# A change to a kernel

A Trainium2 kernel in raw Bass. Each change is traced through the code before it is run; then its result is given, and at the end why.

## The inputs

From the reference program:

~~~python
kernel_name = 'mk_xattn_ffn_d1_seqx_r4_129f37'
~~~

The reference program's inputs, by name, type and shape:

~~~text
x: float32 [4, 512, 512]
ctx_1024: float32 [4, 512, 256]
L0_xattn_Wq: float32 [128, 256]
L0_xattn_bq: float32 [128]
L0_xattn_Wk: float32 [128, 256]
L0_xattn_bk: float32 [128]
L0_ffn_gate_cp: float32 [8134]
L0_ffn_up_cp: float32 [8134]
L0_ffn_down_cp: float32 [8134]
~~~

## The kernel

This version passes the check below.

~~~python
import numpy as np
import concourse.bass as bass
from concourse import mybir
from contextlib import ExitStack
BF16 = mybir.dt.np(mybir.dt.bfloat16)
B, TOK, HID, CTX, DK, INTER = 4, 512, 512, 256, 128, 2048
NCTRL = int(INTER * HID / 128.9)
STEP = (NCTRL - 1) / (INTER * HID - 1)
PERIOD = 1 / STEP
P = 128
NT = HID // P
CLS = 4
MT = INTER // P
G_NODES = 4 * CLS + 1
G_FN = 2 * G_NODES
G_K = 3 * G_FN
WIN = 4
D_NODES = 16
D_FN = 2 * D_NODES
D_CELLS = WIN * (D_NODES - 1)
LAG = 3
CHUNKS = 3 * 4
HALF = 64
WIDTH = PERIOD / 4
S2, S3 = 256.0, 2048.0
EPS = 1e-5
def hermite(u):
    return 2 * u**3 - 3 * u**2 + 1, u**3 - 2 * u**2 + u, 3 * u**2 - 2 * u**3, u**3 - u**2
def basis_at(pos, nodes):
    c = np.clip(np.searchsorted(nodes, pos, side="right") - 1, 0, len(nodes) - 2)
    width = nodes[c + 1] - nodes[c]
    out = np.zeros((len(pos), 2 * len(nodes)))
    for k, h in enumerate(hermite((pos - nodes[c]) / width)):
        out[np.arange(len(pos)), 2 * c + k] = h * (width / WIDTH if k % 2 else 1)
    return out, c
def node_taps(t):
    k = np.floor(t).astype(np.int64)
    f = t - k
    value = 0.5 * np.stack([-f + 2 * f**2 - f**3, 2 - 5 * f**2 + 3 * f**3, f + 4 * f**2 - 3 * f**3, f**3 - f**2], -1)
    slope = 0.5 * np.stack([4 * f - 1 - 3 * f**2, 9 * f**2 - 10 * f, 1 + 8 * f - 9 * f**2, 3 * f**2 - 2 * f], -1)
    return control(k[..., None] + np.arange(-1, 3)), np.stack([value, slope * (WIDTH * STEP)], -2)
def control(k):
    return np.clip(k, 0, NCTRL - 1)
def cell_residual(pos, left, right, knot):
    inside = (knot > left) & (knot < right)
    knot = np.where(inside, knot, right)
    width = right - left
    _, _, value, slope = hermite((pos - left) / width)
    x, e = np.maximum(pos - knot, 0) * STEP, (right - knot) * STEP
    r2 = x**2 - (value * e**2 + slope * 2 * e * width * STEP)
    r3 = x**3 - (value * e**3 + slope * 3 * e**2 * width * STEP)
    return np.where(inside, r2, 0) * S2, np.where(inside, r3, 0) * S3
def gate_layout():
    start = np.arange(INTER) * HID * STEP
    first = PERIOD * (1 - (start - np.floor(start)))
    for offset in np.arange(-4.7, 0, 0.1):
        turn = (first - offset) % PERIOD
        order = np.sort(turn)
        edge = np.array([0] + [order[a * HID - 1:a * HID + 1].mean() for a in range(1, CLS)])
        nodes = np.append((offset + np.arange(4)[:, None] * PERIOD + edge).ravel(), offset + 4 * PERIOD)
        cell = np.searchsorted(nodes, np.arange(HID), side="right") - 1
        if nodes[-1] >= HID - 1 and (np.bincount(cell % CLS) == P).all():
            break
    else:
        raise ValueError("no layout with equal classes")
    cls = np.searchsorted(edge, turn, side="right") - 1
    hidden = np.argsort(cell % CLS, kind="stable")
    rows = np.stack([np.flatnonzero(cls == a) for a in range(CLS)]).reshape(CLS, WIN, P)
    knot = np.rint(start + (offset + turn) * STEP).astype(np.int64)
    return nodes, cell, hidden, rows, knot, start
def constants():
    nodes, cell, hidden, rows, knot, start = gate_layout()
    c, at = {}, {}
    tiles = rows.transpose(1, 0, 2).reshape(MT, P)
    idx, coef = node_taps(start[tiles.T][:, :, None] + nodes * STEP)
    at["g_node"] = idx.reshape(P, MT * G_NODES, 4)
    c["g_coef"] = coef.reshape(P, MT * G_NODES * 8).astype(np.float32)
    u = basis_at(hidden.astype(float), nodes)[0].reshape(CLS, P, G_FN)
    c["g_basis"] = np.tile(u.transpose(1, 0, 2)[:, :, None], (1, 1, 3, 1)).reshape(P, CLS * G_K).astype(np.float32)
    lo = (np.arange(G_K) // G_FN) == 1
    c["g_low"] = np.where(lo, -1.0, 0.0).reshape(G_K, 1).astype(np.float32)
    byclass = rows.reshape(INTER)
    win = np.zeros((32, INTER), np.int64)
    win[:8] = control(knot[byclass] + np.arange(-2, 6)[:, None])
    at["g_win"] = win
    jump = {2: np.array([0.5, -1, 0, 1, -0.5]), 3: np.array([0.5, -2, 3, -2, 0.5])}
    pick = np.zeros((32, CLS, 2, P))
    r2, r3 = np.zeros((P, INTER)), np.zeros((P, INTER))
    for a in range(CLS):
        h = hidden[a * P:(a + 1) * P]
        for n in range(4):
            pick[n:n + 5, a, 0, cell[h] // CLS == n] = jump[2][:, None] / S2
            pick[n:n + 5, a, 1, cell[h] // CLS == n] = jump[3][:, None] / S3
        i = rows[a].ravel()
        place = ((knot[i] + (cell[h] // CLS)[:, None]) - start[i]) * PERIOD
        left, right = nodes[cell[h]][:, None], nodes[cell[h] + 1][:, None]
        r2[:, a * HID:(a + 1) * HID], r3[:, a * HID:(a + 1) * HID] = cell_residual(h[:, None], left, right, place)
    c["g_pick"] = np.tile(pick.reshape(32, CLS * 2 * P), (4, 1)).astype(BF16)
    c["g_winlow"] = np.where(np.arange(P) // 32 % 2 == 1, -1.0, 0.0).reshape(P, 1).astype(np.float32)
    c["g_r2"], c["g_r3"] = r2.astype(np.float16), r3.astype(np.float16)
    window = tiles.reshape(WIN, CLS * P)
    dn = np.stack([np.linspace(w.min(), w.max(), D_NODES) for w in window])
    t = hidden.reshape(NT, P).T[:, None, :, None] * (INTER * STEP) + dn[:, None] * STEP
    idx, coef = node_taps(t)
    at["d_node"] = idx.reshape(P, NT * WIN * D_NODES, 4)
    c["d_coef"] = coef.reshape(P, NT * WIN * D_NODES * 8).astype(np.float32)
    basis, spread = np.zeros((P, MT, D_FN)), np.zeros((HALF, MT, P))
    left, right = dn[:, :-1].ravel(), dn[:, 1:].ravel()
    row0 = hidden * (INTER * STEP)
    kd = np.floor(row0 + right[:, None] * STEP).astype(np.int64)
    at["d_knot"] = np.zeros((2, HALF, 5, HID), np.int64)
    at["d_knot"][:, :D_CELLS] = control(kd[:, None] + np.arange(-2, 3)[:, None])
    place = (kd - row0) * PERIOD
    r2, r3 = np.zeros((P, MT, HID)), np.zeros((P, MT, HID))
    for m in range(MT):
        basis[:, m], k = basis_at(tiles[m].astype(float), dn[m // CLS])
        k = k + (m // CLS) * (D_NODES - 1)
        spread[k, m, np.arange(P)] = 0.5 / S2
        r2[:, m], r3[:, m] = cell_residual(tiles[m][:, None], left[k][:, None], right[k][:, None], place[k])
    c["d_basis"] = basis.reshape(P, MT * D_FN).astype(np.float32)
    c["d_spread"] = np.tile(spread.reshape(HALF, INTER), (2, 1)).astype(BF16)
    c["d_r2"], c["d_r3"] = (r.reshape(P, 4, 4 * HID).transpose(1, 0, 2).astype(np.float16) for r in (r2, r3))
    c["d_low"] = np.where(np.arange(P) // D_FN == 1, -1.0, 0.0).reshape(P, 1).astype(np.float32)
    c["ident"] = np.eye(P, dtype=np.float32)
    return c, at, hidden, tiles
def xattn_spline_ffn_kernel(nc: bass.Bass, d, out: bass.AP):
    f32, f32r, bf16, fp16 = mybir.dt.float32, mybir.dt.float32r, mybir.dt.bfloat16, mybir.dt.float16
    ALU, ACT, AX = mybir.AluOpType, mybir.ActivationFunctionType, mybir.AxisListType
    ctx = ExitStack()
    with ctx:
        def sb(name, shape, dt, stack=ctx):
            return stack.enter_context(nc.sbuf_tensor(name, shape, dt))
        def sem(name):
            return ctx.enter_context(nc.semaphore(name))
        wqk = sb("wqk", [P, 2, CTX // P, DK], f32)
        bqk = sb("bqk", [DK, 2], f32)
        ident = sb("ident", [P, P], f32)
        g_basis = sb("g_basis", [P, CLS, G_K], f32)
        g_low = sb("g_low", [G_K, 1], f32)
        d_low = sb("d_low", [P, 1], f32)
        g_winlow = sb("g_winlow", [P, 1], f32)
        neghalf = sb("neghalf", [P, NT], f32)
        eps = sb("eps", [P, NT], f32)
        ones = sb("ones", [P, 1, 1], f32)
        gu_r = [sb(f"{n}_r", [P, CLS, WIN * P], f32r) for n in ("gate", "up")]
        gu_v = [sb(f"{n}_v", [G_K, MT, P], f32r) for n in ("gate", "up")]
        d_v = sb("d_v", [P, WIN, HID], f32r)
        d_u = sb("d_u", [P, MT, 4, D_FN], f32r)
        ctxT = sb("ctxT", [P, CTX // P, TOK], f32)
        qk = sb("qk", [P, 2, TOK], f32)
        x = sb("x", [P, NT, HID], f32)
        xT = sb("xT", [P, NT, TOK], f32)
        xh = sb("xh", [P, NT, TOK], f32r)
        xl = sb("xl", [P, NT, TOK], f32r)
        prob = sb("prob", [P, NT, TOK], f32)
        ph = sb("ph", [P, NT, TOK], f32r)
        pl = sb("pl", [P, NT, TOK], f32r)
        nmax = sb("nmax", [P, NT], f32)
        rsum = sb("rsum", [P, NT], f32)
        rinv = sb("rinv", [P, NT], f32)
        bst1, bst2 = sb("bst1", [P, NT, 6], f32), sb("bst2", [P, NT, 6], f32)
        mv1, mv2 = sb("mv1", [P, NT, 2], f32), sb("mv2", [P, NT, 2], f32)
        ve1, ve2 = sb("ve1", [P, NT], f32), sb("ve2", [P, NT], f32)
        rstd1, rstd2 = sb("rstd1", [P, NT], f32), sb("rstd2", [P, NT], f32)
        nmr1 = sb("nmr1", [P, NT], f32)
        xn2, xn2T, xn2r, xm = xT, prob, xh, qk
        prep = ExitStack()
        coef = sb("coef", [P, MT, G_NODES, 2, 4], f32, prep)
        gate_pt, up_pt = (sb(n, [P, MT, G_NODES, 1, 4], f32, prep) for n in ("gate_pt", "up_pt"))
        d_coef = sb("d_coef", [P, WIN, NT * D_NODES, 2, 4], f32, prep)
        down_pt = sb("down_pt", [P, WIN, NT * D_NODES, 1, 4], f32, prep)
        basis_f = sb("basis_f", [P, MT, D_FN], f32, prep)
        sb("pad", [P, MT * HID - MT * G_NODES * 16 - WIN * NT * D_NODES * 12 - MT * D_FN], f32, prep)
        prod = sb("prod", [P, 2, CLS * G_NODES * 8], f32, prep)
        fval = sb("fval", [P, 2, CLS * G_FN], f32, prep)
        stack = sb("stack", [P, 2, NT * P], f32, prep)
        prod2 = sb("prod2", [P, 2, 2, HID], f32, prep)
        work = sb("work", [P, 6144], f32, prep)
        pick = sb("pick", [P, CLS, 2, P], bf16, prep)
        knots = sb("knots", [P, 5, HID], f32, prep)
        spread = sb("spread", [P, MT, P], bf16, prep)
        prep.close()
        d_r = sb("d_r", [P, MT, HID], f32r)
        ih = sb("ih", [P, MT, TOK], f32r)
        xres = sb("xres", [P, NT, HID], f32)
        inter = sb("inter", [P, 3, TOK], f32)
        il = sb("il", [P, 2, TOK], f32r)
        zd = sb("zd", [P, WIN, TOK], f32r)
        zg = zd[0:G_K, WIN - 1, :]
        r2g, r3g = (work[:, n * 1024:(n + 1) * 1024].bitcast(fp16) for n in range(2))
        win = work[:, 2048:4096]
        win_h, win_hl = (work[:, 4096 + n * 1024:5120 + n * 1024].bitcast(bf16) for n in range(2))
        rd = [[work[:, s * 2048 + n * 1024:s * 2048 + (n + 1) * 1024].bitcast(fp16) for n in range(2)] for s in range(3)]
        ja, jb = (win[:, n * HID:(n + 1) * HID] for n in range(2))
        jump = [knots[:, 3 + n, 0:HID // 2].bitcast(bf16) for n in range(2)]
        def chunk(k):
            g, slot = k % 4, k % 2
            if k < 8:
                tiles, fn, copies, low = 4, G_FN, 3, 2
                cf, pt = coef[:, 4 * g:4 * g + 4].rearrange("p m n v t -> p (m n) v t"), (gate_pt, up_pt)[k // 4][:, 4 * g:4 * g + 4].rearrange("p m n v t -> p (m n) v t")
                dst = gu_v[k // 4][:, 4 * g:4 * g + 4].rearrange("p m i -> p (m i)")
            else:
                tiles, fn, copies, low = NT, D_FN, 4, 3
                cf, pt = d_coef[:, g], down_pt[:, g]
                dst = d_v[:, g]
            nodes = tiles * fn // 2
            pr = prod[:, slot, 0:nodes * 8]
            val = fval[:, slot, 0:tiles * fn]
            st = stack[:, slot, 0:tiles * copies * fn]
            return dict(nodes=nodes, low=low, coef=cf, points=pt.broadcast_to([P, nodes, 2, 4]), prod=pr, sums=val, dst=dst,
                        val=val.rearrange("p (m f) -> p m f", m=tiles), copies=copies, width=copies * fn,
                        stack=st, parts=st.rearrange("p (m k f) -> p m k f", m=tiles, k=copies))
        bank = [ctx.enter_context(nc.psum_tensor(f"bank{n}", [P, 512], f32)) for n in range(8)]
        gbank, ubank, obank = bank[0:2], bank[2:4], bank[0:4]
        zgbank, zdbank = bank[4], [bank[5], bank[4], bank[5], bank[4]]
        abank = bank[6:8]
        names = """wqk_in bqk_in ident_in basis_in ctx_in x_in xt_in win_in r_in node_in upnode_in dnode_in dbasis_in knot_in
            rd0_in rd1_in rd2_in out_stored
            consts_set win_hi win_split jump_sums jump_k2 jump_c jump_d jump_hi jump_split res_mm res_mul res_done
            tap_mul tap_sum stack_hi stack_done stack_mm stack_out du_hi du_done
            qk_mm qk_done energy_mm max_done exp_done rinv_done prob_done pT_mm ph_done pl_done
            stats1 mv1_done ve1_done rstd1_done nmr_done xh_done xsplit_done xm_mm xm_scaled x1_added
            stats2 mv2_done ve2_done rstd2_done xn2_done xn2T_mm xn2t_copied xn2r_done
            x1_kept zg_mm zg_hi zg_done g_mm u_mm silu_done mult_done ih_done il_done zd_mm zd_hi zd_done
            out_mm out_added"""
        s = {n: sem(n) for n in names.split()}
        def attention_only(st):
            chunks, residuals = iter(range(CHUNKS + 2)), iter(range(2 * CLS + MT))
            def coefficients(count=1):
                for _ in range(count):
                    k = next(chunks)
                    if k < CHUNKS:
                        st.tap_products(k)
                    if 1 <= k <= CHUNKS:
                        st.tap_sums(k - 1)
                    if k >= 2:
                        st.stack_parts(k - 2)
            def residual(count=1):
                for _ in range(count):
                    r = next(residuals)
                    st.residual(r)
                    if r + 2 < 2 * CLS + MT:
                        st.spread(r + 2)
            st.split_windows()
            st.qk(0)
            st.spread(0)
            st.spread(1)
            st.energy(0, 0)
            st.energy(0, 1)
            st.softmax(0, 0)
            st.softmax(0, 1)
            st.energy(0, 2)
            residual()
            st.energy(0, 3)
            st.softmax(0, 2)
            st.softmax(0, 3)
            coefficients()
            residual()
            st.scale(0)
            for t in range(NT):
                st.prob_t(0, t)
                residual()
                coefficients()
                st.split_prob(0, t)
            st.jump_inputs()
            st.split_x(0)
            st.jumps()
            for t in range(2):
                st.xm(0, t)
                residual()
                coefficients()
            st.stats(0)
            coefficients()
            st.mean_shift(0)
            for t in range(NT):
                st.add_xm(0, t)
                if t + 2 < NT:
                    st.xm(0, t + 2)
                residual()
                coefficients()
                residual()
            st.down_factors()
            for t in range(NT):
                st.norm_t(0, t)
                residual(2)
                if t < 2:
                    coefficients()
        def ffn(st, b, a=None):
            st.project(b)
            if a is not None:
                st.qk(a)
            for m in range(MT):
                st.gate_up(b, m)
                if m >= LAG:
                    st.down_basis(b, m - LAG)
                    if (m - LAG) % CLS == CLS - 1:
                        st.down_split(b, (m - LAG) // CLS)
                if a is not None:
                    if m == 1:
                        st.energy(a, 0)
                        st.energy(a, 1)
                        st.softmax(a, 0)
                        st.softmax(a, 1)
                    if m == 2:
                        st.energy(a, 2)
                        st.energy(a, 3)
                        st.softmax(a, 2)
                        st.softmax(a, 3)
                    if m == 5:
                        st.scale(a)
                    if 8 <= m < 8 + NT:
                        st.prob_t(a, m - 8)
                        st.split_prob(a, m - 8)
            if a is not None:
                st.split_x(a)
            st.down(b, 0, range(MT - LAG))
            for m in range(MT - LAG, MT):
                st.down_basis(b, m)
            st.down_split(b, WIN - 1)
            st.down(b, 0, range(MT - LAG, MT))
            st.down(b, 1, range(MT))
            if a is not None:
                st.stats(a)
            st.down_tail(b, 0)
            if a is not None:
                st.mean_shift(a)
                for t in range(NT):
                    st.xm(a, t)
                    st.add_xm(a, t)
            st.down_tail(b, 1)
            st.down(b, 2, range(MT))
            st.down_tail(b, 2)
            if a is not None:
                for t in range(NT):
                    st.norm_t(a, t)
            st.down(b, 3, range(MT))
            st.down_tail(b, 3)
        def program(eng, st):
            attention_only(st)
            with eng.Fori(0, B - 1) as b:
                ffn(st, b, b + 1)
            ffn(st, B - 1)
        block = ctx.enter_context(nc.Block())
        @block.sync
        def _(sp):
            def load(dst, name, signal):
                sp.dma_start(dst, d[name]).then_inc(s[signal], 16)
            load(wqk[:, 0], "wqT", "wqk_in")
            load(wqk[:, 1], "wkT", "wqk_in")
            sp.dma_start(ctxT[:], d["ctxT"][0]).then_inc(s["ctx_in"], 16)
            load(bqk[:, 0:1], "bq", "bqk_in")
            load(bqk[:, 1:2], "bk", "bqk_in")
            for n, name in enumerate(("g_win", "g_win", "u_win", "u_win")):
                load(win[32 * n:32 * n + 32, :], name, "win_in")
            load(pick[:].rearrange("p a k n -> p (a k n)"), "g_pick", "win_in")
            load(g_winlow[:], "g_winlow", "win_in")
            load(r2g, "g_r2", "r_in")
            load(r3g, "g_r3", "r_in")
            load(coef[:].rearrange("p m n v t -> p (m n v t)"), "g_coef", "node_in")
            load(gate_pt[:].rearrange("p m n v t -> p (m n v t)"), "g_node", "node_in")
            load(ident[:], "ident", "ident_in")
            load(up_pt[:].rearrange("p m n v t -> p (m n v t)"), "u_node", "upnode_in")
            sp.dma_start(xT[:], d["xT"][0]).then_inc(s["xt_in"], 16)
            sp.dma_start(x[:], d["x"][0]).then_inc(s["x_in"], 16)
            load(d_coef[:].rearrange("p m n v t -> p (m n v t)"), "d_coef", "dnode_in")
            load(down_pt[:].rearrange("p m n v t -> p (m n v t)"), "d_node", "dnode_in")
            load(knots[:].rearrange("p w n -> p (w n)"), "d_knot", "knot_in")
            load(spread[:].rearrange("p m n -> p (m n)"), "d_spread", "knot_in")
            load(basis_f[:].rearrange("p m n -> p (m n)"), "d_basis", "dbasis_in")
            load(g_basis[:].rearrange("p a n -> p (a n)"), "g_basis", "basis_in")
            load(g_low[:], "g_low", "basis_in")
            load(d_low[:], "d_low", "basis_in")
            def quarter(slot, q):
                for n in range(2):
                    sp.dma_start(rd[slot][n], d[f"d_r{n + 2}"][q]).then_inc(s[f"rd{slot}_in"], 16)
            sp.wait_ge(s["res_mul"], 4 * CLS)
            quarter(0, 0)
            quarter(2, 2)
            sp.wait_ge(s["jump_split"], 2)
            quarter(1, 1)
            sp.wait_ge(s["res_mul"], 2 * (2 * CLS + 4))
            quarter(0, 3)
            def store(b, t):
                sp.wait_ge(s["out_added"], NT * b + t + 1)
                sp.dma_start(out[bass.ds(b, 1), t].rearrange("a p n -> (a p) n"), xres[:, t]).then_inc(s["out_stored"], 16)
            def fetch(src, b):
                return d[src][bass.ds(b, 1)].rearrange("a p t n -> (a p) t n")
            with sp.Fori(0, B - 1) as b:
                if True:
                    sp.wait_ge(s["qk_mm"], 2 * b + 2)
                    sp.dma_start(ctxT[:], fetch("ctxT", b + 1)).then_inc(s["ctx_in"], 16)
                    sp.wait_ge(s["xn2_done"], NT * (b + 1))
                    sp.wait_ge(s["x1_kept"], b + 1)
                    sp.dma_start(x[:], fetch("x", b + 1)).then_inc(s["x_in"], 16)
                    sp.wait_ge(s["xn2T_mm"], NT * (b + 1))
                    sp.dma_start(xT[:], fetch("xT", b + 1)).then_inc(s["xt_in"], 16)
                for t in range(NT):
                    store(b, t)
            for t in range(NT):
                store(B - 1, t)
            sp.wait_ge(s["out_stored"], 16 * NT * B + 1)
        @block.scalar
        def _(act):
            class Stages:
                def split_windows():
                    act.wait_ge(s["win_in"], 6 * 16)
                    nc.scalar.activation(win_h, win, ACT.Copy).then_inc(s["win_hi"], 1)
                def qk(b):
                    for n in range(2):
                        act.wait_ge(s["qk_mm"], 2 * b + n + 1)
                        if n == 0:
                            act.wait_ge(s["bqk_in"], 2 * 16)
                            if not (isinstance(b, int) and b == 0):
                                act.wait_ge(s["x1_added"], NT * b)
                        nc.scalar.activation(qk_[:, n], abank[n][:], ACT.Identity, bias=bqk[:, n:n + 1]).then_inc(s["qk_done"], 1)
                def stats(b):
                    pass
                def energy(b, t):
                    pass
                def softmax(b, t):
                    act.wait_ge(s["max_done"], NT * b + t + 1)
                    if t == 0 and not (isinstance(b, int) and b == 0):
                        act.wait_ge(s["zg_mm"], b)
                    nc.scalar.activation(prob[:, t], abank[t % 2][:], ACT.Exp, bias=nmax[:, t:t + 1],
                                         accum_out=rsum[:, t:t + 1]).then_inc(s["exp_done"], 1)
                def mean_shift(b):
                    pass
                def scale(b):
                    pass
                def spread(r):
                    pass
                def residual(r):
                    pass
                def prob_t(b, t):
                    pass
                def split_prob(b, t):
                    act.wait_ge(s["pT_mm"], NT * b + t + 1)
                    nc.scalar.activation(ph[:, t], abank[t % 2][:], ACT.Copy).then_inc(s["ph_done"], 1)
                def split_x(b):
                    pass
                def tap_products(k):
                    pass
                def tap_sums(k):
                    c = chunk(k)
                    act.wait_ge(s["tap_sum"], k + 1)
                    if k >= 2:
                        act.wait_ge(s["stack_mm"], k - 1)
                    for n in range(c["low"]):
                        last = nc.scalar.activation(c["parts"][:, :, n].bitcast(f32r), c["val"], ACT.Copy)
                    last.then_inc(s["stack_hi"], 1)
                def stack_parts(k):
                    dst = chunk(k)["dst"]
                    act.wait_ge(s["stack_mm"], k + 1)
                    nc.scalar.activation(dst, bank[4 + k % 2][0:dst.shape[0], :], ACT.Copy).then_inc(s["stack_out"], 1)
                def jump_inputs():
                    act.wait_ge(s["knot_in"], 32)
                    nc.scalar.activation(knots[:, 2], knots[:, 2], ACT.Copy, scale=0.75).then_inc(s["jump_k2"], 1)
                def jumps():
                    for k in range(2):
                        act.wait_ge(s["jump_d"], k + 1)
                        nc.scalar.activation(jump[k], (ja, jb)[k], ACT.Copy).then_inc(s["jump_hi"], 1)
                def down_factors():
                    act.wait_ge(s["dbasis_in"], 16)
                    for k in (0, 1, 3):
                        last = nc.scalar.activation(d_u[:, :, k], basis_f[:], ACT.Copy)
                    last.then_inc(s["du_hi"], 1)
                def xm(b, t):
                    pass
                def add_xm(b, t):
                    act.wait_ge(s["xm_mm"], NT * b + t + 1)
                    if t == 0:
                        act.wait_ge(s["nmr_done"], b + 1)
                    if t >= 2:
                        act.wait_ge(s["x1_added"], NT * b + t - 1)
                    nc.scalar.activation(xm_[:, t % 2], abank[t % 2][:], ACT.Identity, bias=nmr1[:, t:t + 1],
                                         scale=rstd1[:, t:t + 1]).then_inc(s["xm_scaled"], 1)
                def norm_t(b, t):
                    act.wait_ge(s["xn2T_mm"], NT * b + t + 1)
                    nc.scalar.activation(xn2T[:, t], abank[t % 2][:], ACT.Copy).then_inc(s["xn2t_copied"], 1)
                def project(b):
                    act.wait_ge(s["zg_mm"], b + 1)
                    if isinstance(b, int) and b == 0 or not isinstance(b, int):
                        act.wait_ge(s["res_done"], 2 * CLS + MT)
                    nc.scalar.activation(zg, zgbank[0:G_K, :], ACT.Copy).then_inc(s["zg_hi"], 1)
                def gate_up(b, m):
                    act.wait_ge(s["g_mm"], MT * b + m + 1)
                    if m >= 3:
                        act.wait_ge(s["il_done"], MT * b + m - 2)
                    nc.scalar.activation(inter[:, m % 3], gbank[m % 2][:], ACT.Silu).then_inc(s["silu_done"], 1)
                def down_basis(b, m):
                    pass
                def down_split(b, w):
                    act.wait_ge(s["zd_mm"], MT * b + CLS * (w + 1))
                    nc.scalar.activation(zd[:, w], zdbank[w][:], ACT.Copy).then_inc(s["zd_hi"], 1)
                def down(b, t, tiles):
                    pass
                def down_tail(b, t):
                    pass
            qk_, xm_ = qk, xm
            program(act, Stages)
        @block.vector
        def _(dve):
            V = nc.vector
            class Stages:
                def split_windows():
                    V.memset(eps[:], EPS)
                    V.memset(ones[:], 1.0).then_inc(s["out_stored"], 1)
                    V.memset(neghalf[:], -0.5).then_inc(s["consts_set"], 1)
                    dve.wait_ge(s["win_hi"], 1)
                    V.scalar_tensor_tensor(win_hl, win_h, g_winlow[:], win, ALU.mult, ALU.add).then_inc(s["win_split"], 1)
                def qk(b):
                    pass
                def stats(b):
                    dve.wait_ge(s["x_in"], 16 * (b + 1))
                    for t in range(NT):
                        last = V.bn_stats(bst1[:, t], x[:, t])
                    last.then_inc(s["stats1"], 1)
                    dve.wait_ge(s["consts_set"], 1)
                    dve.wait_ge(s["stats1"], b + 1)
                    for t in range(NT):
                        last = V.bn_aggr(mv1[:, t], bst1[:, t])
                    last.then_inc(s["mv1_done"], 1)
                def mean_shift(b):
                    dve.wait_ge(s["rstd1_done"], b + 1)
                    V.scalar_tensor_tensor(nmr1[:], mv1[:, :, 0], -1.0, rstd1[:], ALU.mult, ALU.mult).then_inc(s["nmr_done"], 1)
                def energy(b, t):
                    pass
                def softmax(b, t):
                    dve.wait_ge(s["energy_mm"], NT * b + t + 1)
                    V.tensor_reduce(nmax[:, t:t + 1], abank[t % 2][:], AX.X, ALU.max, negate=True).then_inc(s["max_done"], 1)
                def scale(b):
                    dve.wait_ge(s["exp_done"], NT * (b + 1))
                    V.reciprocal(rinv[:], rsum[:]).then_inc(s["rinv_done"], 1)
                    dve.wait_ge(s["rinv_done"], b + 1)
                    for t in range(NT):
                        V.tensor_scalar(prob[:, t], prob[:, t], rinv[:, t:t + 1], None, ALU.mult).then_inc(s["prob_done"], 1)
                def spread(r):
                    pass
                def residual(r):
                    dve.wait_ge(s["res_mm"], r + 1)
                    if r == 0:
                        dve.wait_ge(s["r_in"], 32)
                    if r >= 2:
                        dve.wait_ge(s["res_done"], r - 1)
                    if r < 2 * CLS:
                        c = slice(r % CLS * HID, (r % CLS + 1) * HID)
                        parts = r2g[:, c], r3g[:, c]
                    else:
                        m = r - 2 * CLS
                        if m % 4 == 0:
                            dve.wait_ge(s[f"rd{m // 4 % 3}_in"], 32 * (m // 12 + 1))
                        parts = (rd[m // 4 % 3][n][:, m % 4 * HID:(m % 4 + 1) * HID] for n in range(2))
                    for k, part in enumerate(parts):
                        V.tensor_tensor(prod2[:, r % 2, k], bank[2 * (r % 2) + k][:], part, ALU.mult).then_inc(s["res_mul"], 1)
                def prob_t(b, t):
                    pass
                def split_prob(b, t):
                    dve.wait_ge(s["ph_done"], NT * b + t + 1)
                    V.tensor_tensor(pl[:, t], abank[t % 2][:], ph[:, t].bitcast(f32), ALU.subtract).then_inc(s["pl_done"], 1)
                def split_x(b):
                    dve.wait_ge(s["xt_in"], 16 * (b + 1))
                    dve.wait_ge(s["u_mm"], MT * b)
                    V.tensor_copy(xh[:], xT[:]).then_inc(s["xh_done"], 1)
                    dve.wait_ge(s["xh_done"], b + 1)
                    V.tensor_tensor(xl[:], xT[:], xh[:].bitcast(f32), ALU.subtract).then_inc(s["xsplit_done"], 1)
                def tap_products(k):
                    pass
                def tap_sums(k):
                    c = chunk(k)
                    dve.wait_ge(s["tap_mul"], k + 1)
                    if k >= 2:
                        dve.wait_ge(s["stack_done"], k - 1)
                    V.tensor_reduce(c["sums"], c["prod"].rearrange("p (n t) -> p n t", t=4), AX.X, ALU.add).then_inc(s["tap_sum"], 1)
                def stack_parts(k):
                    c = chunk(k)
                    dve.wait_ge(s["stack_hi"], k + 1)
                    V.tensor_tensor(c["parts"][:, :, c["low"]].bitcast(f32r), c["val"], c["parts"][:, :, 0], ALU.subtract).then_inc(s["stack_done"], 1)
                def jump_inputs():
                    pass
                def jumps():
                    dve.wait_ge(s["jump_sums"], 4)
                    V.scalar_tensor_tensor(ja, jb, 2.0, ja, ALU.mult, ALU.add).then_inc(s["jump_d"], 1)
                    V.scalar_tensor_tensor(knots[:, 0], knots[:, 1], -4.0, knots[:, 0], ALU.mult, ALU.add).then_inc(s["jump_c"], 1)
                    dve.wait_ge(s["jump_k2"], 1)
                    dve.wait_ge(s["jump_c"], 1)
                    dve.wait_ge(s["jump_d"], 1)
                    V.scalar_tensor_tensor(jb, knots[:, 0], S2 / S3, knots[:, 2], ALU.mult, ALU.add).then_inc(s["jump_d"], 1)
                    for k in range(2):
                        dve.wait_ge(s["jump_hi"], k + 1)
                        V.tensor_tensor(jump[k][HALF:P], (ja, jb)[k][HALF:P], jump[k][HALF:P], ALU.subtract).then_inc(s["jump_split"], 1)
                def down_factors():
                    dve.wait_ge(s["du_hi"], 1)
                    V.tensor_tensor(d_u[:, :, 2], basis_f[:], d_u[:, :, 0].bitcast(f32), ALU.subtract).then_inc(s["du_done"], 1)
                def xm(b, t):
                    pass
                def add_xm(b, t):
                    dve.wait_ge(s["xm_scaled"], NT * b + t + 1)
                    V.tensor_tensor(x[:, t], x[:, t], xm_[:, t % 2], ALU.add).then_inc(s["x1_added"], 1)
                    dve.wait_ge(s["x1_added"], NT * b + t + 1)
                    V.bn_stats(bst2[:, t], x[:, t]).then_inc(s["stats2"], 1)
                    dve.wait_ge(s["consts_set"], 1)
                    dve.wait_ge(s["stats2"], NT * b + t + 1)
                    V.bn_aggr(mv2[:, t], bst2[:, t]).then_inc(s["mv2_done"], 1)
                    if t:
                        normalise(b, t - 1)
                    if t == NT - 1:
                        normalise(b, t)
                def norm_t(b, t):
                    dve.wait_ge(s["xn2t_copied"], NT * b + t + 1)
                    V.tensor_copy(xn2r[:, t], xn2T[:, t]).then_inc(s["xn2r_done"], 1)
                def project(b):
                    dve.wait_ge(s["zg_hi"], b + 1)
                    dve.wait_ge(s["basis_in"], 3 * 16)
                    V.scalar_tensor_tensor(zg, zg.bitcast(f32), g_low[:], zgbank[0:G_K, :], ALU.mult, ALU.add).then_inc(s["zg_done"], 1)
                def gate_up(b, m):
                    dve.wait_ge(s["silu_done"], MT * b + m + 1)
                    dve.wait_ge(s["u_mm"], MT * b + m + 1)
                    V.tensor_tensor(inter[:, m % 3], inter[:, m % 3], ubank[m % 2][:], ALU.mult).then_inc(s["mult_done"], 1)
                    dve.wait_ge(s["mult_done"], MT * b + m + 1)
                    V.tensor_copy(ih[:, m], inter[:, m % 3]).then_inc(s["ih_done"], 1)
                def down_basis(b, m):
                    pass
                def down_split(b, w):
                    dve.wait_ge(s["zd_hi"], WIN * b + w + 1)
                    V.scalar_tensor_tensor(zd[:, w], zd[:, w].bitcast(f32), d_low[:], zdbank[w][:], ALU.mult, ALU.add).then_inc(s["zd_done"], 1)
                def down(b, t, tiles):
                    pass
                def down_tail(b, t):
                    dve.wait_ge(s["out_mm"], NT * b + t + 1)
                    dve.wait_ge(s["x1_kept"], b + 1)
                    V.tensor_tensor(xres[:, t], xres[:, t], obank[t][:], ALU.add).then_inc(s["out_added"], 1)
            def normalise(b, t):
                dve.wait_ge(s["rstd2_done"], NT * b + t + 1)
                V.tensor_scalar(xn2[:, t], x[:, t], mv2[:, t, 0:1], rstd2[:, t:t + 1], ALU.subtract, ALU.mult).then_inc(s["xn2_done"], 1)
            xm_ = xm
            program(dve, Stages)
        @block.gpsimd
        def _(pool):
            G = nc.gpsimd
            class Stages:
                def split_windows():
                    pass
                def qk(b):
                    pass
                def stats(b):
                    pool.wait_ge(s["consts_set"], 1)
                    pool.wait_ge(s["mv1_done"], b + 1)
                    G.tensor_tensor(ve1[:], mv1[:, :, 1], eps[:], ALU.add).then_inc(s["ve1_done"], 1)
                    pool.wait_ge(s["ve1_done"], b + 1)
                    G.tensor_tensor(rstd1[:], ve1[:], neghalf[:], ALU.pow).then_inc(s["rstd1_done"], 1)
                def energy(b, t):
                    pass
                def softmax(b, t):
                    pass
                def mean_shift(b):
                    pass
                def scale(b):
                    pass
                def spread(r):
                    pass
                def residual(r):
                    pool.wait_ge(s["res_mul"], 2 * r + 2)
                    if r < 2 * CLS:
                        dst = gu_r[r // CLS][:, r % CLS]
                    else:
                        if r == 2 * CLS:
                            pool.wait_ge(s["tap_mul"], 8)
                        if r == 2 * CLS + 8:
                            pool.wait_ge(s["tap_mul"], CHUNKS)
                        if r == 2 * CLS + MT - 2:
                            pool.wait_ge(s["du_done"], 1)
                        dst = d_r[:, r - 2 * CLS]
                    G.tensor_tensor(dst, prod2[:, r % 2, 0], prod2[:, r % 2, 1], ALU.add).then_inc(s["res_done"], 1)
                def prob_t(b, t):
                    pass
                def split_prob(b, t):
                    pass
                def split_x(b):
                    pass
                def tap_products(k):
                    c = chunk(k)
                    if k in (0, 4, 8):
                        need, count = {0: ("node_in", 32), 4: ("upnode_in", 16), 8: ("dnode_in", 32)}[k]
                        pool.wait_ge(s[need], count)
                    if k >= 2:
                        pool.wait_ge(s["tap_sum"], k - 1)
                    G.tensor_tensor(c["prod"].rearrange("p (n v t) -> p n v t", v=2, t=4), c["coef"], c["points"], ALU.mult).then_inc(s["tap_mul"], 1)
                def tap_sums(k):
                    pass
                def stack_parts(k):
                    pass
                def jump_inputs():
                    pool.wait_ge(s["knot_in"], 32)
                    pool.wait_ge(s["win_split"], 1)
                    G.tensor_tensor(ja, knots[:, 0], knots[:, 4], ALU.subtract).then_inc(s["jump_sums"], 1)
                    G.tensor_tensor(jb, knots[:, 3], knots[:, 1], ALU.subtract).then_inc(s["jump_sums"], 1)
                    pool.wait_ge(s["jump_sums"], 2)
                    G.tensor_tensor(knots[:, 0], knots[:, 0], knots[:, 4], ALU.add).then_inc(s["jump_sums"], 1)
                    G.tensor_tensor(knots[:, 1], knots[:, 1], knots[:, 3], ALU.add).then_inc(s["jump_sums"], 1)
                def jumps():
                    pass
                def down_factors():
                    pass
                def xm(b, t):
                    pass
                def add_xm(b, t):
                    pool.wait_ge(s["mv2_done"], NT * b + t + 1)
                    G.tensor_tensor(ve2[:, t:t + 1], mv2[:, t, 1:2], eps[:, t:t + 1], ALU.add).then_inc(s["ve2_done"], 1)
                    pool.wait_ge(s["ve2_done"], NT * b + t + 1)
                    G.tensor_tensor(rstd2[:, t:t + 1], ve2[:, t:t + 1], neghalf[:, t:t + 1], ALU.pow).then_inc(s["rstd2_done"], 1)
                def norm_t(b, t):
                    pass
                def project(b):
                    pool.wait_ge(s["res_done"], 2 * CLS + MT)
                    pool.wait_ge(s["x1_added"], NT * (b + 1))
                    pool.wait_ge(s["out_stored"], 16 * NT * b + 1)
                    G.tensor_tensor(xres[:], x[:], ones[:].broadcast_to([P, NT, HID]), ALU.mult).then_inc(s["x1_kept"], 1)
                def gate_up(b, m):
                    pool.wait_ge(s["ih_done"], MT * b + m + 1)
                    if m >= 2:
                        pool.wait_ge(s["zd_mm"], MT * b + m - 1)
                    G.tensor_tensor(il[:, m % 2], inter[:, m % 3], ih[:, m].bitcast(f32), ALU.subtract).then_inc(s["il_done"], 1)
                def down_basis(b, m):
                    pass
                def down_split(b, w):
                    pass
                def down(b, t, tiles):
                    pass
                def down_tail(b, t):
                    pass
            program(pool, Stages)
        @block.tensor
        def _(pe):
            mm = nc.tensor.matmul
            class Stages:
                def split_windows():
                    pe.wait_ge(s["wqk_in"], 2 * 16)
                def qk(b):
                    pe.wait_ge(s["ctx_in"], 16 * (b + 1))
                    pe.wait_ge(s["xn2t_copied"], NT * b)
                    for n in range(2):
                        for c in range(CTX // P):
                            last = mm(abank[n][:], wqk[:, n, c], ctxT[:, c], start=c == 0, stop=c == CTX // P - 1)
                        last.then_inc(s["qk_mm"], 1)
                def stats(b):
                    pass
                def energy(b, t):
                    if t == 0:
                        pe.wait_ge(s["qk_done"], 2 * b + 2)
                    if t >= 2:
                        pe.wait_ge(s["exp_done"], NT * b + t - 1)
                    mm(abank[t % 2][:], qk_[:, 0, t * P:(t + 1) * P], qk_[:, 1], start=True, stop=True).then_inc(s["energy_mm"], 1)
                def softmax(b, t):
                    pass
                def mean_shift(b):
                    pass
                def scale(b):
                    pass
                def residual(r):
                    pass
                def spread(r):
                    if r >= 2:
                        pe.wait_ge(s["res_mul"], 2 * (r - 1))
                    if r == 0:
                        pe.wait_ge(s["win_split"], 1)
                    if r == 2 * CLS:
                        pe.wait_ge(s["jump_split"], 2)
                    for k in range(2):
                        dst = bank[2 * (r % 2) + k][:]
                        if r < 2 * CLS:
                            p, c = HALF * (r // CLS), slice(r % CLS * HID, (r % CLS + 1) * HID)
                            last = mm(dst, pick[p:p + HALF, r % CLS, k], win_hl[p:p + HALF, c], start=True, stop=True)
                        else:
                            last = mm(dst, spread_[:, r - 2 * CLS], jump[k], start=True, stop=True)
                    last.then_inc(s["res_mm"], 1)
                def prob_t(b, t):
                    if t == 0:
                        pe.wait_ge(s["ident_in"], 16)
                        pe.wait_ge(s["prob_done"], NT * (b + 1))
                    if t >= 2:
                        pe.wait_ge(s["pl_done"], NT * b + t - 1)
                    for m in range(NT):
                        last = nc.tensor.transpose(abank[t % 2][:, m * P:(m + 1) * P], prob[:, m, t * P:(t + 1) * P], ident[:])
                    last.then_inc(s["pT_mm"], 1)
                def split_prob(b, t):
                    pass
                def split_x(b):
                    pass
                def tap_products(k):
                    pass
                def tap_sums(k):
                    pass
                def stack_parts(k):
                    c = chunk(k)
                    if k == 0:
                        pe.wait_ge(s["ident_in"], 16)
                    pe.wait_ge(s["stack_done"], k + 1)
                    if k >= 2:
                        pe.wait_ge(s["stack_out"], k - 1)
                    for n in range(4):
                        last = nc.tensor.transpose(bank[4 + k % 2][0:c["width"], n * P:(n + 1) * P],
                                                   c["stack"][:, n * c["width"]:(n + 1) * c["width"]], ident[:])
                    last.then_inc(s["stack_mm"], 1)
                def jump_inputs():
                    pass
                def jumps():
                    pass
                def down_factors():
                    pass
                def xm(b, t):
                    if t == 0:
                        pe.wait_ge(s["xsplit_done"], b + 1)
                        pe.wait_ge(s["pl_done"], NT * (b + 1))
                    if t >= 2:
                        pe.wait_ge(s["xm_scaled"], NT * b + t - 1)
                    c = slice(t * P, (t + 1) * P)
                    for n in range(NT):
                        mm(abank[t % 2][:], xh[:, n, c], ph[:, n], start=n == 0, stop=False)
                        mm(abank[t % 2][:], xh[:, n, c], pl[:, n], start=False, stop=False)
                        last = mm(abank[t % 2][:], xl[:, n, c], ph[:, n], start=False, stop=n == NT - 1)
                    last.then_inc(s["xm_mm"], 1)
                def add_xm(b, t):
                    pass
                def norm_t(b, t):
                    if t == 0:
                        pe.wait_ge(s["xn2_done"], NT * (b + 1))
                        pe.wait_ge(s["xm_scaled"], NT * (b + 1))
                    if t >= 2:
                        pe.wait_ge(s["xn2t_copied"], NT * b + t - 1)
                    for l in range(NT):
                        last = nc.tensor.transpose(abank[t % 2][:, l * P:(l + 1) * P], xn2[:, l, t * P:(t + 1) * P], ident[:])
                    last.then_inc(s["xn2T_mm"], 1)
                def project(b):
                    pe.wait_ge(s["xn2t_copied"], NT * (b + 1))
                    pe.wait_ge(s["stack_out"], CHUNKS)
                    pe.wait_ge(s["basis_in"], 3 * 16)
                    for a in range(CLS):
                        last = mm(zgbank[0:G_K, :], g_basis[:, a], xn2T[:, a], start=a == 0, stop=a == CLS - 1)
                    last.then_inc(s["zg_mm"], 1)
                def gate_up(b, m):
                    w, a = m // CLS, m % CLS
                    if m == 0:
                        pe.wait_ge(s["zg_done"], b + 1)
                        pe.wait_ge(s["xn2r_done"], NT * (b + 1))
                        pe.wait_ge(s["res_done"], 2 * CLS + MT)
                    for n, (dst, read) in enumerate(((gbank, "silu_done"), (ubank, "mult_done"))):
                        if m >= 2:
                            pe.wait_ge(s[read], MT * b + m - 1)
                        mm(dst[m % 2][:], gu_r[n][:, a, w * P:(w + 1) * P], xn2r[:, a], start=True, stop=False)
                    for n, (dst, done) in enumerate(((gbank, "g_mm"), (ubank, "u_mm"))):
                        mm(dst[m % 2][:], gu_v[n][:, m], zg, start=False, stop=True).then_inc(s[done], 1)
                def down_basis(b, m):
                    w, a = m // CLS, m % CLS
                    if a == 0 and w >= 2:
                        pe.wait_ge(s["zd_done"], WIN * b + w - 1)
                    if m == 0:
                        pe.wait_ge(s["du_done"], 1)
                    pe.wait_ge(s["il_done"], MT * b + m + 1)
                    u = d_u[:, m].rearrange("p k f -> p (k f)")
                    mm(zdbank[w][:], u, ih[:, m], start=a == 0, stop=False)
                    mm(zdbank[w][:], u, il[:, m % 2], start=False, stop=a == CLS - 1).then_inc(s["zd_mm"], 1)
                def down_split(b, w):
                    pass
                def down(b, t, tiles):
                    if t == 0:
                        if tiles[0] == 0:
                            pe.wait_ge(s["silu_done"], MT * b + MT - 1)
                        pe.wait_ge(s["ih_done"], MT * b + tiles[-1] + 1)
                    if t == 1:
                        pe.wait_ge(s["mult_done"], MT * (b + 1))
                    for m in tiles:
                        mm(obank[t][:], ih[:, m, t * P:(t + 1) * P], d_r[:, m], start=m == 0, stop=False)
                def down_tail(b, t):
                    if t == 0:
                        pe.wait_ge(s["zd_done"], WIN * (b + 1))
                    for w in range(WIN):
                        last = mm(obank[t][:], zd[:, w, t * P:(t + 1) * P], d_v[:, w], start=False, stop=w == WIN - 1)
                    last.then_inc(s["out_mm"], 1)
            qk_, spread_ = qk, spread
            program(pe, Stages)
def kernel(x, ctx_1024, L0_xattn_Wq, L0_xattn_bq, L0_xattn_Wk, L0_xattn_bk, L0_ffn_gate_cp, L0_ffn_up_cp, L0_ffn_down_cp):
    import concourse.bacc as bacc
    from concourse.bass_utils import run_bass_kernel_spmd
    c, at, hidden, _ = constants()
    x, ctx_1024, wq, bq, wk, bk, gate, up, down = (np.asarray(a) for a in (
        x, ctx_1024, L0_xattn_Wq, L0_xattn_bq, L0_xattn_Wk, L0_xattn_bk, L0_ffn_gate_cp, L0_ffn_up_cp, L0_ffn_down_cp))
    x, context = x[:, :, hidden], ctx_1024[:, hidden]
    def tiled(a):
        return a.reshape(*a.shape[:-2], -1, P, a.shape[-1]).swapaxes(-3, -2)
    arrays = dict(
        c, x=tiled(x), xT=tiled(x.swapaxes(1, 2)), ctxT=tiled(context.swapaxes(1, 2)),
        wqT=tiled(wq.T), wkT=tiled(wk.T), bq=bq.reshape(DK, 1), bk=bk.reshape(DK, 1),
        g_node=gate[at["g_node"]].reshape(P, -1), u_node=up[at["g_node"]].reshape(P, -1),
        g_win=gate[at["g_win"]], u_win=up[at["g_win"]],
        d_node=down[at["d_node"]].reshape(P, -1), d_knot=down[at["d_knot"]].reshape(P, -1))
    arrays = {f"in_{k}": np.ascontiguousarray(v) for k, v in arrays.items()}
    nc = bacc.Bacc("TRN2", target_bir_lowering=False, num_devices=1)
    d = {k[3:]: nc.dram_tensor(k, v.shape, mybir.dt.from_np(v.dtype), kind="ExternalInput").ap() for k, v in arrays.items()}
    out = nc.dram_tensor("out", (B, NT, P, HID), mybir.dt.float32, kind="ExternalOutput").ap()
    xattn_spline_ffn_kernel(nc, d, out)
    got = run_bass_kernel_spmd(nc, [arrays], core_ids=[0]).results[0]["out"]
    back = np.argsort(hidden)
    return np.ascontiguousarray(got.reshape(B, TOK, HID)[:, :, back])
~~~

## The check

Each version is built for the chip and then run in the instruction-level simulator with its race detector on. The run must end, and the outputs must be finite and agree with the reference within bounds. A version can fail by a data race, a semaphore race, a deadlock, NaN or inf, wrong values, a read of memory that it has not written, or a refusal by the build. The simulator fills memory that was never written with NaN and refuses most reads of bytes that still belong to an earlier tile. The race detector takes semaphore waits and drains, with what follows from them, as order. Queue order serves between TensorE's matmuls and transposes, except in the row-tile case below; on another engine it does not order a compute instruction's write after an earlier compute instruction's read, whatever the distance. It also counts as data races, when nothing orders them, two engines on one PSUM bank and 32-partition quadrant, reads included; two matmuls from different row tiles of one tiling mode into one bank and quadrant; and two Pool instructions in which different Q7 cores both read or both write the same 16 partitions, the cores being counted from each operand's start partition. A wait on an engine's compute instruction covers its earlier compute instructions. Most reads of SBUF or PSUM bytes last written under another tensor's name are refused, padding included.

## Change 1, to the kernel above

~~~diff
--- before.py
+++ after.py
@@ -239,7 +239,7 @@
                 for _ in range(count):
                     r = next(residuals)
                     st.residual(r)
-                    if r + 2 < 2 * CLS + MT:
+                    if r + 2 < 2 * CLS or 2 * CLS <= r < 2 * CLS + MT - 2:
                         st.spread(r + 2)
             st.split_windows()
             st.qk(0)
@@ -250,41 +250,57 @@
             st.softmax(0, 0)
             st.softmax(0, 1)
             st.energy(0, 2)
+            coefficients()
             residual()
             st.energy(0, 3)
             st.softmax(0, 2)
             st.softmax(0, 3)
             coefficients()
-            residual()
             st.scale(0)
+            st.prob_t(0, 0)
+            st.prob_t(0, 1)
+            residual(2)
+            coefficients()
             for t in range(NT):
-                st.prob_t(0, t)
+                st.split_prob(0, t)
+                if t + 2 < NT:
+                    st.prob_t(0, t + 2)
                 residual()
                 coefficients()
-                st.split_prob(0, t)
+            st.split_x(0)
+            st.xm(0, 0)
+            st.xm(0, 1)
             st.jump_inputs()
-            st.split_x(0)
-            st.jumps()
-            for t in range(2):
-                st.xm(0, t)
-                residual()
-                coefficients()
             st.stats(0)
             coefficients()
             st.mean_shift(0)
+            st.add_xm(0, 0)
+            st.xm(0, 2)
+            st.jumps()
+            residual()
+            st.spread(2 * CLS)
+            st.spread(2 * CLS + 1)
+            coefficients()
+            st.add_xm(0, 1)
+            st.xm(0, 3)
+            residual(2)
+            coefficients()
+            st.add_xm(0, 2)
+            residual(2)
+            coefficients()
+            st.add_xm(0, 3)
+            residual(2)
+            coefficients()
+            st.down_factors()
+            st.norm_t(0, 0)
+            st.norm_t(0, 1)
+            residual(2)
+            coefficients()
             for t in range(NT):
-                st.add_xm(0, t)
+                st.cast_t(0, t)
                 if t + 2 < NT:
-                    st.xm(0, t + 2)
-                residual()
-                coefficients()
-                residual()
-            st.down_factors()
-            for t in range(NT):
-                st.norm_t(0, t)
+                    st.norm_t(0, t + 2)
                 residual(2)
-                if t < 2:
-                    coefficients()
         def ffn(st, b, a=None):
             st.project(b)
             if a is not None:
@@ -333,6 +349,7 @@
             if a is not None:
                 for t in range(NT):
                     st.norm_t(a, t)
+                    st.cast_t(a, t)
             st.down(b, 3, range(MT))
             st.down_tail(b, 3)
         def program(eng, st):
@@ -474,9 +491,11 @@
                         act.wait_ge(s["x1_added"], NT * b + t - 1)
                     nc.scalar.activation(xm_[:, t % 2], abank[t % 2][:], ACT.Identity, bias=nmr1[:, t:t + 1],
                                          scale=rstd1[:, t:t + 1]).then_inc(s["xm_scaled"], 1)
-                def norm_t(b, t):
+                def cast_t(b, t):
                     act.wait_ge(s["xn2T_mm"], NT * b + t + 1)
                     nc.scalar.activation(xn2T[:, t], abank[t % 2][:], ACT.Copy).then_inc(s["xn2t_copied"], 1)
+                def norm_t(b, t):
+                    pass
                 def project(b):
                     act.wait_ge(s["zg_mm"], b + 1)
                     if isinstance(b, int) and b == 0 or not isinstance(b, int):
@@ -605,9 +624,11 @@
                         normalise(b, t - 1)
                     if t == NT - 1:
                         normalise(b, t)
-                def norm_t(b, t):
+                def cast_t(b, t):
                     dve.wait_ge(s["xn2t_copied"], NT * b + t + 1)
                     V.tensor_copy(xn2r[:, t], xn2T[:, t]).then_inc(s["xn2r_done"], 1)
+                def norm_t(b, t):
+                    pass
                 def project(b):
                     dve.wait_ge(s["zg_hi"], b + 1)
                     dve.wait_ge(s["basis_in"], 3 * 16)
@@ -708,6 +729,8 @@
                     G.tensor_tensor(ve2[:, t:t + 1], mv2[:, t, 1:2], eps[:, t:t + 1], ALU.add).then_inc(s["ve2_done"], 1)
                     pool.wait_ge(s["ve2_done"], NT * b + t + 1)
                     G.tensor_tensor(rstd2[:, t:t + 1], ve2[:, t:t + 1], neghalf[:, t:t + 1], ALU.pow).then_inc(s["rstd2_done"], 1)
+                def cast_t(b, t):
+                    pass
                 def norm_t(b, t):
                     pass
                 def project(b):
@@ -830,6 +853,8 @@
                     for l in range(NT):
                         last = nc.tensor.transpose(abank[t % 2][:, l * P:(l + 1) * P], xn2[:, l, t * P:(t + 1) * P], ident[:])
                     last.then_inc(s["xn2T_mm"], 1)
+                def cast_t(b, t):
+                    pass
                 def project(b):
                     pe.wait_ge(s["xn2t_copied"], NT * (b + 1))
                     pe.wait_ge(s["stack_out"], CHUNKS)
~~~

### Trace

1. The diff, hunk by hunk.
- Hunk 1 changes the guard in `residual`: `st.spread(r + 2)` now runs for r+2 < 8 or 8 <= r < 22. It touches banks 0-3, `res_mm` and `res_mul`.
- Hunk 2 rewrites the order in `attention_only`: `coefficients`, `residual`, `prob_t`, `split_prob`, `xm`, `add_xm`, `jumps`, explicit `spread(2 * CLS)` and `spread(2 * CLS + 1)`, `norm_t`, `cast_t`. It touches abank (banks 6-7), banks 4-5 and most prologue semaphores.
- Hunk 3 adds `st.cast_t(a, t)` after `norm_t` in `ffn`.
- Hunks 4-7 move the Act and DVE bodies of `norm_t` to `cast_t`, with `pass` for both on the engines without work. `xn2T_mm`, `xn2t_copied` and `xn2r_done` are touched.

2. Do the spreads still cover 0 to 23 in order? `residuals` yields 24 numbers. The calls are: r0; r1-2; r3-6 in the loop; r7; r8-9; r10-11; r12-13; r14-15; then 8 in the last loop, r16-23. That totals 1+2+4+1+2+2+2+2+8 = 24. Spreads 0 and 1 are explicit, r0-r5 issue 2-7, r6 and r7 issue none, 8 and 9 are explicit, and r8-r21 issue 10-23. Every residual has its `res_mm`.

3. Can spread 8 overwrite a bank still being read? It writes banks 0 and 1, last read by residual 6. `pe.wait_ge(s["res_mul"], 2 * (r - 1))` is 14 there, which is both multiplies of r=6. Spread 9 needs 16, residual 7, which DVE issues just before. Spread 8 also waits `jump_split` >= 2, and `jumps` stands ahead of it on DVE and Act. The banks are guarded and the order is feasible.

4. Does moving `jumps` past residual 6 disturb operands? `ja`, `jb` lie in `win` (work 2048-4096), while spreads 2-7 read `win_hl` (work 5120-6144). `jump_inputs` on Pool waits `win_split` and `knot_in`. DVE `jumps` waits `jump_sums` 4, Act then waits `jump_d`. The SP quarter loads 0 and 2 wait `res_mul` 16, so `win_hl` is no longer needed; quarter 1 waits `jump_split` 2, after `ja`, `jb` are consumed. These are ordered.

5. Is abank safe with `prob_t(0,0)` and `prob_t(0,1)` both issued first? t=0 waits `prob_done` 4, which follows `exp_done` 4, so both banks' energy reads are over. t=2 waits `pl_done` 1, t=3 waits `pl_done` 2; DVE's subtract follows Act's `ph_done`, so both readers of the bank are covered. `xm(0,0)` waits `pl_done` 4. `xm(0,2)` waits `xm_scaled` 1, supplied by Act `add_xm(0,0)`, which precedes Act `jumps` and needs only `xm_mm` 1 and `nmr_done` 1.

6. Is the transpose pipeline safe? `norm_t(0,0)` waits `xn2_done` 4 and `xm_scaled` 4; `norm_t(0,1)` takes abank[1]. `cast_t(0,0)` on Act waits `xn2T_mm` 1 and increments `xn2t_copied`; `norm_t(0,2)` waits `xn2t_copied` 1, `norm_t(0,3)` waits 2. DVE reads `xn2T` in SBUF after `xn2t_copied`, then writes `xh` as `xn2r`; that count implies the PE transposes, issued after all `xm` matmuls that read `xh`, and matmuls complete in program order as the Trainium skill's tensor engine page ("TensorE: Matmul & The Clock Gate") states. In `ffn` the pair runs back to back, the old sequence.

7. Do Pool's guards on `d_r` overwriting the prep tables hold? At r=8, `tap_mul` >= 8 needs products 0-7, and at r=16, `tap_mul` >= 12 needs products 0-11. So the calls of `coefficients()` must be counted:
- after `energy(0, 2)`: k=0
- after `softmax(0, 3)`: k=1
- after `residual(2)` ahead of the loop: k=2
- in the loop, t=0..3: k=3, 4, 5, 6
- after `stats(0)`: k=7
- after the two explicit spreads: k=8
- after `add_xm(0, 1)`'s residuals: k=9
- after `add_xm(0, 2)`'s: k=10
- after `add_xm(0, 3)`'s: k=11
- after `norm_t(0, 1)`'s residuals: k=12

Products 0-7 precede r8 and product 11 precedes r16, so both Pool waits can be met. The list, however, has only 13 entries.

8. Is 13 enough? `iter(range(CHUNKS + 2))` with `CHUNKS = 3 * 4` yields 14 numbers, k=0..13, and nothing demands that it be exhausted. The old order called 1 + 4 + 2 + 1 + 4 + 2 = 14 times. The removed `if t < 2: coefficients()` gave two calls, and only one call stands near `norm_t` now. Work by k: `tap_products(k)` for k < 12, `tap_sums(k - 1)`, `stack_parts(k - 2)`. At k=12, `tap_sums(11)` and `stack_parts(10)` run. `stack_parts(11)` would come at k=13 and is never emitted on any engine.

9. Consequence. In `stack_parts`, Act's `.then_inc(s["stack_out"], 1)` fires once per chunk 0-10, so `stack_out` ends at 11. No other instruction increments it. `project(0)` on PE, the first stage of the first `ffn` in the loop, has `pe.wait_ge(s["stack_out"], CHUNKS)`, that is 12. PE stops there and `zg_mm` stays 0. Act stops at `act.wait_ge(s["zg_mm"], b + 1)`, DVE at `zg_hi`, Pool at `ih_done` 1 in `gate_up` after writing `xres`, and SP at `qk_mm` 2*0+2 passes, then it proceeds to `xn2T_mm` and stops on `out_added` 1. Nothing outside PE can raise `stack_out`.

10. Could an earlier wait stall, or a race come first? Chunk k's DVE reduction waits `tap_mul` k+1, and Pool product k waits `tap_sum` k-1, from the preceding call. Act `tap_sums(k)` waits `stack_mm` k-1, issued in the preceding call by PE. DVE residual r waits `res_done` r-1, Pool's residual r-2. `normalise(0, 3)` waits `rstd2_done` 4, from Pool's `add_xm(0,3)`, placed after residual 11 there and on DVE alike. Quarter 3 waits `res_mul` 24, residual 11, before DVE needs it at r=20. The prologue runs through. Pool's `xres` write overlies `work` but waits `res_done` 24, after every `rd` read. No unordered pair appears.

11. Weighing. The reordered banks, the late spreads and the split `cast_t` close on their waits. The missing fourteenth `coefficients()` call leaves `stack_out` at 11 against a wait for 12, on every schedule, before any output is stored. The forecast is a hang at PE's `project(0)`.

Verdict before the run: it deadlocks (chance of passing: 2 in 100).

### Result

The version deadlocked.

~~~text
DeadlockException: Deadlock detected!
simulate(): machine quiescent with 6 timeline(s) still parked — deadlock:
  The program has branches, so an instruction said to be still to come may never run.
  Core 0: PE is stuck at I-1667 (EventSemaphore, just before kernel.py:863): stack_out (Sem135) is 11 and must be >= 12. Everything found on this core that adds to it has run; ACT I-280 (Activation, kernel.py:471) is the last in program order.
  Core 0: PL is stuck at I-1253 (TensorTensor, kernel.py:745): ih_done (Sem174) is 0 and must be >= 1. DVE I-781 (TensorCopy, kernel.py:641) would add 1, but comes 5 instructions after I-771, where DVE is stuck; 31 more instructions would add to it.
  Core 0: ACT is stuck at I-297 (EventSemaphore, just before kernel.py:503): zg_mm (Sem167) is 0 and must be >= 1. PE I-1671 (Matmult, kernel.py:863) would add 1, but comes 4 instructions after I-1667, where PE is stuck; 1 more instruction would add to it.
  Core 0: SP is stuck at I-2324 (FusedRegOps, just before kernel.py:402): out_added (Sem180) is 0 and must be >= 1. DVE I-964 (TensorTensor, kernel.py:652) would add 1, but comes 106 instructions after I-771, where DVE is stuck; 7 more instructions would add to it.
  Core 0: DVE is stuck at I-771 (EventSemaphore, just before kernel.py:635): zg_hi (Sem168) is 0 and must be >= 1. ACT I-298 (Activation, kernel.py:503) would add 1, but comes 2 instructions after I-297, where ACT is stuck; 1 more instruction would add to it.
~~~

## Trying a fix

Steps 7 to 9 found this: the message's `stack_out` is 11 against PE's wait for 12. The thirteen `coefficients()` calls never draw k=13, so `stack_parts(11)` is missing. The repair supplies that call inside the last `cast_t` loop, before `project(0)` and after k=12.

~~~diff
--- before.py
+++ after.py
@@ -302,4 +302,6 @@
                     st.norm_t(0, t + 2)
                 residual(2)
+                if t == 0:
+                    coefficients()
         def ffn(st, b, a=None):
             st.project(b)
~~~

Fourteen calls exhaust k=0 to 13, so `stack_parts(11)` raises `stack_out` to 12 before `project(0)`. Its stage needs `stack_hi` 12 from the k=12 call and `stack_out` 10; residuals 16 and 17 and `norm_t(0, 2)`, which precede it, need nothing from it. It uses bank 5 and the stack buffer, both untouched until after `project(0)`. The remaining risk is a race or wrong value that the hang concealed in the reordered prologue or in the batch loop, and it looks small. Chance of passing: 92 in 100.

The patched version passed the check.

The pass confirms that the added call raises `stack_out` to the count that `project(0)` waits for, and that the reordered prologue and the batch loop complete with right values; the patched version was not run on a chip. It cures the fault: chunk 11 is now stacked and copied into `d_v`. No existing wait is changed, the call emits only its own stage's waits, and the whole change is kept. Other positions for the fourteenth call in the last loop were not tested.

## Why change 1 failed

The deciding rule comes from the code: a wait can pass only if enough increments are emitted, and a staged iterator emits its last stage only when it is drawn to the end. Before the change, the two calls under `if t < 2:` completed the fourteen. Lowering the wait would have let `down_tail` use `d_v[:, 3]` unwritten. A chip would hang too, since the debugging page of the Trainium skill lists unsatisfiable semaphore waits as a cause of hangs; not run there.

The trace in hindsight. The trace's forecast was right. Steps 7 and 8 decided it, and they hold. Step 9 named each engine's stopping point, and the message confirms all five. One sentence is false: step 9 ends by saying that nothing outside PE can raise `stack_out`, but Act raises it in its `stack_parts`, as step 9 itself says earlier. The hang stands because Act's eleven increments have all run and no twelfth is emitted. The failing run settles that the prologue runs through to `project(0)`, as step 10 held. The pass of the patched version bears out that the reordered banks, the late spreads and the split `cast_t` hid no second fault that the check finds.

To carry over. When a reordering moves or merges calls that drain a staged iterator, count the calls against its full length, including the trailing stages, and compare the last stage's increments with the wait that consumes them.
